# Sharing the softmax normalisation between the Vector engine and GpSimd, with one completion semaphore per engine

A Trainium2 kernel in raw Bass, reviewed for correctness before it was run.

## The reference

~~~python
import numpy as np
import jax
import jax.numpy as jnp
def _softmax(x, axis=-1):
    return jax.nn.softmax(x, axis=axis)
def _gelu(x):
    return jax.nn.gelu(x, approximate=True)
def _silu(x):
    return jax.nn.silu(x)
def _sigmoid(x):
    return jax.nn.sigmoid(x)
def _layernorm(x, axis=-1, eps=1e-05):
    m = jnp.mean(x, axis=axis, keepdims=True)
    v = jnp.var(x, axis=axis, keepdims=True)
    return (x - m) / jnp.sqrt(v + eps)
def _scatter_add(tgt, idx, src, axis=0):
    return tgt.at[idx].add(src)
def _segment_sum(src, seg, n):
    return jax.ops.segment_sum(src, seg, n)
kernel_name = 'mk_conv_seq_d1_conv_nchw256_r4_248427'
def setup_inputs(seed: int=0):
    np.random.seed(seed)
    _w = jnp.asarray
    def _rec_inputs():
        import jax
        import jax.numpy as jnp
        _gk = jax.random.key(seed)
        x = 7.22e-05 + 1 * jax.random.normal(jax.random.fold_in(_gk, 1), (8, 64, 16, 16), jnp.float32)
        return x
    x = _rec_inputs()
    def _L0_conv_setup():
        import jax, jax.numpy as jnp
        import numpy as np
        EPS = 1e-05
        GROUPS = 32
        def group_norm(x, w, b):
            B, C, H, W = x.shape
            g = GROUPS
            xr = x.reshape(B, g, C // g, H * W)
            mean = xr.mean(axis=(2, 3), keepdims=True)
            var = xr.var(axis=(2, 3), keepdims=True)
            h = ((xr - mean) / jnp.sqrt(var + EPS)).reshape(B, C, H, W)
            return h * w[None, :, None, None] + b[None, :, None, None]
        key = jax.random.key(seed)
        ks = jax.random.split(key, 7)
        B, C, H, W = (8, 64, 16, 16)
        d = C // 8
        x = jax.random.normal(ks[0], (B, C, H, W), dtype=jnp.float32)
        norm_w = 1.0 + 0.1 * jax.random.normal(ks[1], (C,), dtype=jnp.float32)
        norm_b = 0.1 * jax.random.normal(ks[2], (C,), dtype=jnp.float32)
        s = 1.0 / np.sqrt(C)
        Wq = jax.random.normal(ks[3], (d, C), dtype=jnp.float32) * s
        Wk = jax.random.normal(ks[4], (d, C), dtype=jnp.float32) * s
        Wv = jax.random.normal(ks[5], (C, C), dtype=jnp.float32) * s
        Wproj = jax.random.normal(ks[6], (C, C), dtype=jnp.float32) * s
        gamma = jnp.full((1,), 0.5, dtype=jnp.float32)
        return {'x': x, 'norm_w': norm_w, 'norm_b': norm_b, 'Wq': Wq, 'Wk': Wk, 'Wv': Wv, 'Wproj': Wproj, 'gamma': gamma}
    _L0_conv_all = _L0_conv_setup()
    _L0_conv_in = {k: v for k, v in _L0_conv_all.items() if k in ('norm_w', 'norm_b', 'Wq', 'Wk', 'Wv', 'Wproj', 'gamma')}
    del _L0_conv_all
    return {'x': x, 'L0_conv_norm_w': _L0_conv_in['norm_w'], 'L0_conv_norm_b': _L0_conv_in['norm_b'], 'L0_conv_Wq': _L0_conv_in['Wq'], 'L0_conv_Wk': _L0_conv_in['Wk'], 'L0_conv_Wv': _L0_conv_in['Wv'], 'L0_conv_Wproj': _L0_conv_in['Wproj'], 'L0_conv_gamma': _L0_conv_in['gamma']}
def reference(x, L0_conv_norm_w, L0_conv_norm_b, L0_conv_Wq, L0_conv_Wk, L0_conv_Wv, L0_conv_Wproj, L0_conv_gamma):
    import jax
    import jax.numpy as jnp
    def _L0_conv_ref(x, norm_w, norm_b, Wq, Wk, Wv, Wproj, gamma):
        import jax, jax.numpy as jnp
        import numpy as np
        EPS = 1e-05
        GROUPS = 32
        def group_norm(x, w, b):
            B, C, H, W = x.shape
            g = GROUPS
            xr = x.reshape(B, g, C // g, H * W)
            mean = xr.mean(axis=(2, 3), keepdims=True)
            var = xr.var(axis=(2, 3), keepdims=True)
            h = ((xr - mean) / jnp.sqrt(var + EPS)).reshape(B, C, H, W)
            return h * w[None, :, None, None] + b[None, :, None, None]
        B, C, H, W = x.shape
        N = H * W
        h = group_norm(x, norm_w, norm_b)
        hf = h.reshape(B, C, N)
        d = Wq.shape[0]
        q = jnp.einsum('dc,bcn->bnd', Wq, hf)
        k = jnp.einsum('dc,bcn->bdn', Wk, hf)
        v = jnp.einsum('oc,bcn->bno', Wv, hf)
        scale = d ** (-0.5)
        attn = jax.nn.softmax(jnp.einsum('bnd,bdm->bnm', q, k) * scale, axis=-1)
        out = jnp.einsum('bnm,bmo->bno', attn, v)
        out = out.transpose(0, 2, 1).reshape(B, C, H, W)
        proj = jnp.einsum('oc,bchw->bohw', Wproj, out)
        return x + gamma[0] * proj
    def _gn(v, G=32, eps=1e-05):
        B_, C_, H_, W_ = v.shape
        g = v.reshape(B_, G, C_ // G, H_, W_)
        m = jnp.mean(g, axis=(2, 3, 4), keepdims=True)
        s = jnp.var(g, axis=(2, 3, 4), keepdims=True)
        return ((g - m) / jnp.sqrt(s + eps)).reshape(v.shape)
    def _ln_c(v, eps=1e-06):
        m = jnp.mean(v, axis=1, keepdims=True)
        s = jnp.var(v, axis=1, keepdims=True)
        return (v - m) / jnp.sqrt(s + eps)
    def _ln_t(v, eps=1e-05):
        m = jnp.mean(v, axis=-1, keepdims=True)
        s = jnp.var(v, axis=-1, keepdims=True)
        return (v - m) / jnp.sqrt(s + eps)
    def _to_tokens(v):
        B_, C_, H_, W_ = v.shape
        return v.reshape(B_, C_, H_ * W_).transpose(0, 2, 1)
    def _from_tokens(t, like):
        B_, C_, H_, W_ = like.shape
        return t.transpose(0, 2, 1).reshape(B_, C_, H_, W_)
    x = _L0_conv_ref(x, L0_conv_norm_w, L0_conv_norm_b, L0_conv_Wq, L0_conv_Wk, L0_conv_Wv, L0_conv_Wproj, L0_conv_gamma)
    return x
_drawn_inputs = setup_inputs
def setup_inputs(seed=0):
    import zlib
    import numpy as np
    out = dict(_drawn_inputs(seed))
    spreads = {}
    factors = {'L0_conv_norm_w': 2.878}
    for name, (base, spread) in spreads.items():
        noise = np.random.default_rng([zlib.crc32(name.encode()), seed]).standard_normal(out[name].shape)
        drawn = base * np.exp(spread * noise) if base else spread * noise
        out[name] = jnp.asarray(drawn.astype(out[name].dtype))
    for name, factor in factors.items():
        out[name] = (out[name] * factor).astype(out[name].dtype)
    return out
~~~

## The kernel before

This version passed the check below.

~~~python
from contextlib import ExitStack
import concourse.bass as bass
from concourse import mybir
ALU = mybir.AluOpType
ACT = mybir.ActivationFunctionType
AX_X = mybir.AxisListType.X
F32 = mybir.dt.float32
F32R = mybir.dt.float32r
BF16 = mybir.dt.bfloat16
B, C, HH, WW = 8, 64, 16, 16
N = HH * WW
GROUPS = 32
CPG = C // GROUPS
D = C // 8
EPS = 1e-5
SCALE = float(D) ** -0.5
P = 128
PAIRS = B // 2
QUADS = B // 4
PARTS = 4
ROWS = PARTS * D
NH = N // P
NORM_W, NORM_B, GAMMA, QMASK, KMASK = range(5)
WQ = KMASK + 1
WK = WQ + 2 * ROWS
WV = WK + 2 * ROWS
WPROJ = WV + P
PACK_COLS = WPROJ + P
NORMED_BY_POOL = ()
COPIED_BY_DVE = (1,4)
WARM = (3968, 768, 896, 384)
def build_attention(nc, x, pack, out):
    x_pairs = x.rearrange("(j s) c n -> j (s c) n", s=2)
    out_pairs = out.rearrange("(j s) c n -> j (s c) n", s=2)
    with ExitStack() as ctx:
        def sb(name, shape, dt=F32):
            return ctx.enter_context(nc.sbuf_tensor(name, shape, dt))
        def bank(name):
            return ctx.enter_context(nc.psum_tensor(name, [P, 512], F32))
        def sem(name):
            return ctx.enter_context(nc.semaphore(name))
        X = sb("X", [P, PAIRS, N])
        par = sb("par", [P, PACK_COLS])
        zeros = sb("zeros", [P, 512], BF16)
        neg_half_g = sb("neg_half_g", [P, P])
        ident = sb("ident", [P, P])
        exponent = sb("exponent", [P, 2])
        warm_exp = sb("warm_exp", [P, 1])
        stats = sb("stats", [P, PAIRS, 6])
        mv = sb("mv", [P, PAIRS, 2])
        dev = sb("dev", [P, PAIRS])
        dev2 = sb("dev2", [P, PAIRS])
        var = sb("var", [P, PAIRS])
        neg_mean = sb("neg_mean", [P, PAIRS])
        rstd = sb("rstd", [P, PAIRS])
        mul = sb("mul", [P, PAIRS])
        XC = sb("XC", [P, PAIRS, N])
        H = sb("H", [P, PAIRS, N])
        WU = sb("WU", [P, P])
        QKhi = sb("QKhi", [P, QUADS, 2 * N], F32R)
        Qs = sb("Qs", [P, QUADS, N], F32R)
        Ks = sb("Ks", [P, QUADS, N], F32R)
        WQS = sb("WQS", [P, 2 * ROWS])
        U = sb("U", [P, PAIRS, NH, P])
        negmax = sb("negmax", [P, B, NH])
        den = sb("den", [P, B, NH])
        rec = sb("rec", [P, B, NH])
        E = sb("E", [P, B, NH, N])
        A = sb("A", [P, B, NH, N])
        AT = sb("AT", [P, B, NH, N])
        Y = sb("Y", [P, PAIRS, N])
        bank_t = [bank("t0"), bank("t1")]
        bank_q, bank_k = bank_t
        bank_s = [bank(f"s{i}") for i in range(4)]
        bank_u = bank("bank_u")
        bank_o = bank("bank_o")
        bank_gn = [bank_s[3], bank_s[2]]
        bank_m = bank_o
        last = PAIRS - 1
        outputs = [(p, slice(0, N), (bank_o, bank_u)[p % 2]) for p in range(last)]
        outputs += [(last, slice(0, P), bank_u), (last, slice(P, N), bank_o)]
        x_in = [sem(f"x_in{j}") for j in range(PAIRS)]
        par_in = sem("par_in")
        zeros_set, neg_g_set, ident_set = sem("zeros_set"), sem("neg_g_set"), sem("ident_set")
        exponent_set, wq_scaled, pool_chain = sem("exponent_set"), sem("wq_scaled"), sem("pool_chain")
        stats_done, mv_done, group_stats = sem("stats_done"), sem("mv_done"), sem("group_stats")
        dev_done, dev2_done, var_done, neg_mean_done = sem("dev_done"), sem("dev2_done"), sem("var_done"), sem("neg_mean_done")
        rstd_done, mul_done = sem("rstd_done"), sem("mul_done")
        center_even, center_odd = sem("center_even"), sem("center_odd")
        h_even, h_act = sem("h_even"), sem("h_act")
        wu_ready, wu_kept = sem("wu_ready"), sem("wu_kept")
        qk_ready, qk_high, qk_stacked = sem("qk_ready"), sem("qk_high"), sem("qk_stacked")
        u_ready, u_kept = sem("u_ready"), sem("u_kept")
        s_ready, max_done, exp_done = sem("s_ready"), sem("max_done"), sem("exp_done")
        rec_done, normed = sem("rec_done"), [sem("normed0"), sem("normed1")]
        turned, at_even, at_odd = sem("turned"), sem("at_even"), sem("at_odd")
        pv_ready = sem("pv_ready")
        y_done, y_out = sem("y_done"), sem("y_out")
        block = ctx.enter_context(nc.Block())
        @block.sync
        def _(sp):
            for j in (0, 2):
                sp.dma_start(X[:, j, :], x_pairs[j]).then_inc(x_in[j], 16)
            for j in range(last):
                sp.wait_ge(y_done, j + 1)
                sp.dma_start(out_pairs[j], Y[:, j, :]).then_inc(y_out, 16)
            for h in range(NH):
                tokens = slice(h * P, (h + 1) * P)
                sp.wait_ge(y_done, PAIRS + h)
                sp.dma_start(out_pairs[last][:, tokens], Y[:, last, tokens]).then_inc(y_out, 16)
            sp.wait_ge(y_out, 16 * (last + NH))
        @block.gpsimd
        def _(pool):
            nc.gpsimd.memset(ident[:], 0.0).then_inc(pool_chain, 1)
            nc.gpsimd.memset(neg_half_g[:], -1.0 / CPG).then_inc(pool_chain, 1)
            pool.wait_ge(pool_chain, 1)
            nc.gpsimd.affine_select(out=ident[:], in_=ident[:], compare_op=ALU.not_equal, fill=1.0, base=0,
                                    pattern=[[-1, P]], channel_multiplier=1).then_inc(ident_set, 1)
            blocks = neg_half_g[:].rearrange("p (g c) -> p g c", c=CPG)
            pool.wait_ge(pool_chain, 2)
            nc.gpsimd.affine_select(out=blocks, in_=blocks, compare_op=ALU.is_ge, fill=0.0, base=0,
                                    pattern=[[-CPG, P // CPG], [0, CPG]], channel_multiplier=1).then_inc(pool_chain, 1)
            pool.wait_ge(pool_chain, 3)
            nc.gpsimd.affine_select(out=blocks, in_=blocks, compare_op=ALU.is_ge, fill=0.0, base=CPG - 1,
                                    pattern=[[CPG, P // CPG], [0, CPG]], channel_multiplier=-1).then_inc(neg_g_set, 1)
            nc.gpsimd.memset(exponent[:], -0.5).then_inc(exponent_set, 1)
            pool.wait_ge(exponent_set, 1)
            for q in range(QUADS):
                two = slice(2 * q, 2 * q + 2)
                pool.wait_ge(var_done, q + 1)
                nc.gpsimd.tensor_tensor(rstd[:, two], var[:, two], exponent[:], ALU.pow).then_inc(rstd_done, 1)
                if q == 0:
                    pool.wait_ge(par_in, 16)
                    nc.gpsimd.tensor_scalar(WQS[:], par[:, WQ:WQ + 2 * ROWS], SCALE, None,
                                            ALU.mult).then_inc(wq_scaled, 1)
            pool.wait_ge(mul_done, 2)
            pool.wait_ge(center_even, 2)
            nc.gpsimd.tensor_scalar(H[:, 2, :], XC[:, 2, :], mul[:, 2:3], par[:, NORM_B:NORM_B + 1], ALU.mult,
                                    ALU.add).then_inc(h_even, 1)
            for b, h in NORMED_BY_POOL:
                pool.wait_ge(rec_done, b + 1)
                nc.gpsimd.tensor_scalar(A[:, b, h, :], E[:, b, h, :], rec[:, b, h:h + 1], None,
                                        ALU.mult).then_inc(normed[h], 1)
        @block.scalar
        def _(act):
            for j in (1, 3):
                act.dma_start(X[:, j, :], x_pairs[j]).then_inc(x_in[j], 16)
            act.dma_start(par[:], pack).then_inc(par_in, 16)
            act.wait_ge(zeros_set, 1)
            nc.scalar.activation(warm_exp[:], zeros[:, 0:1], ACT.Exp)
            def keep_high(q, t):
                act.wait_ge(qk_ready, 2 * q + t + 1)
                nc.scalar.copy(QKhi[:, q, t * N:(t + 1) * N], (bank_q, bank_k)[t][:, 0:N]).then_inc(qk_high, 1)
            def norm_odd(q):
                j = 2 * q + 1
                act.wait_ge(mul_done, q + 1)
                act.wait_ge(center_odd, q + 1)
                act.wait_ge(par_in, 16)
                nc.scalar.activation(H[:, j, :], XC[:, j, :], ACT.Identity, bias=par[:, NORM_B:NORM_B + 1],
                                     scale=mul[:, j:j + 1]).then_inc(h_act, 1)
            def center(q):
                j = 2 * q + 1
                act.wait_ge(x_in[j], 16)
                act.wait_ge(neg_mean_done, q + 1)
                nc.scalar.activation(XC[:, j, :], X[:, j, :], ACT.Identity,
                                     bias=neg_mean[:, j:j + 1]).then_inc(center_odd, 1)
            def keep_u(q):
                act.wait_ge(u_ready, q + 1)
                nc.scalar.copy(U[:, 2 * q:2 * q + 2, :, :].rearrange("p j h c -> p (j h c)"), bank_u[:]).then_inc(u_kept, 1)
            def exps(b):
                act.wait_ge(max_done, b + 1)
                for h in range(NH):
                    nc.scalar.activation(E[:, b, h, :], bank_s[b % 4][:, h * N:(h + 1) * N], ACT.Exp,
                                         bias=negmax[:, b, h:h + 1], accum_out=den[:, b, h:h + 1]).then_inc(exp_done, 1)
            def keep_turned(b):
                act.wait_ge(turned, b + 1)
                nc.scalar.copy(AT[:, b, :, :].rearrange("p m n -> p (m n)"),
                               bank_t[b % 2][:]).then_inc((at_even, at_odd)[b % 2], 1)
            def keep_wu():
                act.wait_ge(wu_ready, 1)
                nc.scalar.activation(WU[:], bank_m[:, 0:P], ACT.Copy,
                                     scale=par[:, GAMMA:GAMMA + 1]).then_inc(wu_kept, 1)
            center(0)
            keep_wu()
            norm_odd(0)
            center(1)
            keep_high(0, 0)
            keep_high(0, 1)
            norm_odd(1)
            keep_u(0)
            exps(0)
            exps(1)
            keep_u(1)
            for b in range(2, B):
                exps(b)
                if b - 2 not in COPIED_BY_DVE:
                    keep_turned(b - 2)
            keep_turned(B - 2)
        @block.vector
        def _(dve):
            nc.vector.memset(zeros[:], 0.0).then_inc(zeros_set, 1)
            def channel_stats(j):
                dve.wait_ge(x_in[j], 16)
                nc.vector.bn_stats(stats[:, j, :], X[:, j, :]).then_inc(stats_done, 1)
            def channel_mean_var(j):
                dve.wait_ge(stats_done, j + 1)
                nc.vector.bn_aggr(mv[:, j, :], stats[:, j, :]).then_inc(mv_done, 1)
            def of_quad(q):
                return slice(2 * q, 2 * q + 2), bank_gn[q][:, 0:4].rearrange("p (j t) -> p t j", t=2)
            def group_deviation(q):
                two, neg = of_quad(q)
                dve.wait_ge(group_stats, q + 1)
                nc.vector.tensor_tensor(dev[:, two], neg[:, 0, :], mv[:, two, 0], ALU.add).then_inc(dev_done, 1)
                nc.vector.tensor_copy(neg_mean[:, two], neg[:, 0, :]).then_inc(neg_mean_done, 1)
                dve.wait_ge(dev_done, q + 1)
                nc.vector.tensor_tensor(dev2[:, two], dev[:, two], dev[:, two], ALU.mult).then_inc(dev2_done, 1)
            def group_var(q):
                two, neg = of_quad(q)
                dve.wait_ge(dev2_done, q + 1)
                nc.vector.scalar_tensor_tensor(out=var[:, two], in0=dev2[:, two], scalar=EPS, in1=neg[:, 1, :],
                                               op0=ALU.add, op1=ALU.subtract).then_inc(var_done, 1)
            def center(q):
                j = 2 * q
                dve.wait_ge(neg_mean_done, q + 1)
                nc.vector.tensor_scalar(XC[:, j, :], X[:, j, :], neg_mean[:, j:j + 1], None,
                                        ALU.add).then_inc(center_even, 1)
            def factor(q):
                two = slice(2 * q, 2 * q + 2)
                if q == 0:
                    dve.wait_ge(par_in, 16)
                dve.wait_ge(rstd_done, q + 1)
                nc.vector.tensor_scalar(mul[:, two], rstd[:, two], par[:, NORM_W:NORM_W + 1], None,
                                        ALU.mult).then_inc(mul_done, 1)
            def norm_first():
                dve.wait_ge(center_even, 1)
                dve.wait_ge(mul_done, 1)
                nc.vector.tensor_scalar(H[:, 0, :], XC[:, 0, :], mul[:, 0:1], par[:, NORM_B:NORM_B + 1], ALU.mult,
                                        ALU.add).then_inc(h_even, 1)
            def keep_high(q, t):
                dve.wait_ge(qk_ready, 2 * q + t + 1)
                nc.vector.tensor_copy(QKhi[:, q, t * N:(t + 1) * N], (bank_q, bank_k)[t][:, 0:N]).then_inc(qk_high, 1)
            def stack(q, t):
                dst, src, mask = ((Qs, bank_q, QMASK), (Ks, bank_k, KMASK))[t]
                dve.wait_ge(qk_high, 2 * q + t + 1)
                nc.vector.scalar_tensor_tensor(out=dst[:, q, :], in0=QKhi[:, q, t * N:(t + 1) * N].bitcast(F32),
                                               scalar=par[:, mask:mask + 1], in1=src[:, 0:N],
                                               op0=ALU.mult, op1=ALU.add).then_inc(qk_stacked, 1)
            def row_max(b):
                dve.wait_ge(s_ready, b + 1)
                nc.vector.tensor_reduce(negmax[:, b, :], bank_s[b % 4][:].rearrange("p (h m) -> p h m", h=NH),
                                        AX_X, ALU.max, negate=True).then_inc(max_done, 1)
            def reciprocal(b):
                dve.wait_ge(exp_done, NH * (b + 1))
                nc.vector.reciprocal(rec[:, b, :], den[:, b, :]).then_inc(rec_done, 1)
            def normalize(b):
                dve.wait_ge(rec_done, b + 1)
                for h in range(NH):
                    if (b, h) not in NORMED_BY_POOL:
                        nc.vector.tensor_scalar(A[:, b, h, :], E[:, b, h, :], rec[:, b, h:h + 1], None,
                                                ALU.mult).then_inc(normed[h], 1)
            def keep_turned(b):
                dve.wait_ge(turned, b + 1)
                nc.vector.tensor_copy(AT[:, b, :, :].rearrange("p m n -> p (m n)"), bank_t[b % 2][:]).then_inc((at_even, at_odd)[b % 2], 1)
            def residual(n):
                p, tokens, bank = outputs[n]
                dve.wait_ge(pv_ready, n + 1)
                nc.vector.tensor_tensor(Y[:, p, tokens], bank[:, tokens], X[:, p, tokens],
                                        ALU.add).then_inc(y_done, 1)
            channel_stats(0)
            channel_stats(1)
            channel_mean_var(0)
            channel_mean_var(1)
            channel_stats(2)
            group_deviation(0)
            group_var(0)
            center(0)
            channel_stats(3)
            channel_mean_var(2)
            channel_mean_var(3)
            factor(0)
            norm_first()
            group_deviation(1)
            group_var(1)
            center(1)
            factor(1)
            stack(0, 0)
            stack(0, 1)
            row_max(0)
            row_max(1)
            keep_high(1, 0)
            keep_high(1, 1)
            stack(1, 0)
            stack(1, 1)
            for b in range(B):
                reciprocal(b)
                if b + 2 < B:
                    row_max(b + 2)
                normalize(b)
                if b - 1 in COPIED_BY_DVE:
                    keep_turned(b - 1)
                if b % 2 == 1 and b >= 5:
                    residual(b // 2 - 2)
            keep_turned(B - 1)
            residual(last - 1)
            for h in range(NH):
                residual(last + h)
        @block.tensor
        def _(pe):
            pe.wait_ge(zeros_set, 1)
            def keep_warm(stage, bank):
                left = WARM[stage]
                while left > 0:
                    n = min(left, 512)
                    nc.tensor.matmul(bank[:, 0:n], zeros[:, 0:P], zeros[:, 0:n], start=True, stop=True)
                    left -= n
            def weights_u():
                pe.wait_ge(par_in, 16)
                nc.tensor.matmul(bank_m[:, 0:P], par[:, WV:WV + P], par[:, WPROJ:WPROJ + P], start=True,
                                 stop=True).then_inc(wu_ready, 1)
            def group_stats_of(q):
                if q == 0:
                    pe.wait_ge(neg_g_set, 1)
                pe.wait_ge(mv_done, 2 * q + 2)
                nc.tensor.matmul(bank_gn[q][:, 0:4], neg_half_g[:],
                                 mv[:, 2 * q:2 * q + 2, :].rearrange("p j t -> p (j t)"), start=True,
                                 stop=True).then_inc(group_stats, 1)
            def project_qk(q):
                if q == 0:
                    pe.wait_ge(wq_scaled, 1)
                pe.wait_ge(h_even, q + 1)
                pe.wait_ge(h_act, q + 1)
                if q >= 1:
                    pe.wait_ge(qk_stacked, 2 * q)
                for dst, w in ((bank_q, WQS[:]), (bank_k, par[:, WK:WK + 2 * ROWS])):
                    for i, j in enumerate((2 * q, 2 * q + 1)):
                        mm = nc.tensor.matmul(dst[2 * ROWS * i:2 * ROWS * (i + 1), 0:N], w, H[:, j, :], start=True, stop=True)
                    mm.then_inc(qk_ready, 1)
            def project_u(q):
                if q == 0:
                    pe.wait_ge(wu_kept, 1)
                else:
                    pe.wait_ge(u_kept, q)
                for i, j in enumerate((2 * q, 2 * q + 1)):
                    for h in range(NH):
                        k = (i * NH + h) * P
                        mm = nc.tensor.matmul(bank_u[:, k:k + P], H[:, j, h * P:(h + 1) * P], WU[:], start=True,
                                              stop=True)
                mm.then_inc(u_ready, 1)
            def scores_by_query(p):
                if p % 2 == 0:
                    pe.wait_ge(qk_stacked, p + 2)
                for b in (2 * p, 2 * p + 1):
                    if p >= 2:
                        pe.wait_ge(exp_done, NH * (b - 3))
                    r = ROWS * (b % 4)
                    for h in range(NH):
                        mm = nc.tensor.matmul(bank_s[b % 4][:, h * N:(h + 1) * N],
                                              Qs[r:r + ROWS, b // 4, h * P:(h + 1) * P], Ks[r:r + ROWS, b // 4, :],
                                              start=True, stop=True)
                    mm.then_inc(s_ready, 1)
            def turn_attention(b):
                if b == 0:
                    pe.wait_ge(ident_set, 1)
                    pe.wait_ge(qk_stacked, 2 * QUADS)
                if b >= 2:
                    pe.wait_ge((at_even, at_odd)[b % 2], b // 2)
                for h in range(NH):
                    pe.wait_ge(normed[h], b + 1)
                    for m in range(NH):
                        mm = nc.tensor.transpose(bank_t[b % 2][:, m * N + h * P:m * N + (h + 1) * P],
                                                 A[:, b, h, m * P:(m + 1) * P], ident[:])
                mm.then_inc(turned, 1)
            def weigh_values(n):
                p, tokens, bank = outputs[n]
                pe.wait_ge(at_even, p + 1)
                pe.wait_ge(at_odd, p + 1)
                if p % 2 == 0:
                    pe.wait_ge(u_kept, p // 2 + 1)
                if n == 0:
                    pe.wait_ge(wu_kept, 1)
                if n == 1:
                    pe.wait_ge(u_kept, QUADS)
                if n >= 2:
                    pe.wait_ge(y_done, n - 1)
                for m in range(NH):
                    for i in range(2):
                        mm = nc.tensor.matmul(bank[i * C:(i + 1) * C, tokens], U[:, p, m, i * C:(i + 1) * C],
                                              AT[:, 2 * p + i, m, tokens], start=(m == 0), stop=(m == NH - 1))
                mm.then_inc(pv_ready, 1)
            keep_warm(0, bank_s[0])
            group_stats_of(0)
            keep_warm(1, bank_s[0])
            weights_u()
            keep_warm(2, bank_s[0])
            group_stats_of(1)
            keep_warm(3, bank_s[0])
            project_qk(0)
            project_u(0)
            scores_by_query(0)
            project_qk(1)
            project_u(1)
            scores_by_query(1)
            for p in range(PAIRS):
                if p + 2 < PAIRS:
                    scores_by_query(p + 2)
                turn_attention(2 * p)
                if p == last:
                    turn_attention(2 * p + 1)
                if p >= 1:
                    weigh_values(p - 1)
                if p < last:
                    turn_attention(2 * p + 1)
            for h in range(NH):
                weigh_values(last + h)
def pack_parameters(norm_w, norm_b, Wq, Wk, Wv, Wproj, gamma, np):
    pack = np.zeros((P, PACK_COLS), np.float32)
    part = (np.arange(P) % ROWS) // D
    pack[:, QMASK] = np.where(part >= 2, -1.0, 0.0)
    pack[:, KMASK] = np.where(part % 2 == 1, -1.0, 0.0)
    for s in range(2):
        rows = slice(s * C, (s + 1) * C)
        pack[rows, NORM_W], pack[rows, NORM_B] = norm_w, norm_b
        for part in range(PARTS):
            k = s * ROWS + part * D
            pack[rows, WQ + k:WQ + k + D] = Wq.T
            pack[rows, WK + k:WK + k + D] = Wk.T
        pack[rows, WV + s * C:WV + (s + 1) * C] = Wv
        pack[rows, WPROJ + s * C:WPROJ + (s + 1) * C] = Wproj.T
    pack[:, GAMMA] = gamma[0]
    return pack
def kernel(x, L0_conv_norm_w, L0_conv_norm_b, L0_conv_Wq, L0_conv_Wk, L0_conv_Wv, L0_conv_Wproj, L0_conv_gamma):
    import numpy as np
    import concourse.bacc as bacc
    from concourse.bass_utils import run_bass_kernel_spmd
    x = np.ascontiguousarray(x).reshape(B, C, N)
    pack = pack_parameters(*(np.asarray(v) for v in (L0_conv_norm_w, L0_conv_norm_b, L0_conv_Wq, L0_conv_Wk,
                                                      L0_conv_Wv, L0_conv_Wproj, L0_conv_gamma)), np)
    nc = bacc.Bacc("TRN2", target_bir_lowering=False, num_devices=1)
    arrays = {"x_dram": x, "pack_dram": pack}
    args = [nc.dram_tensor(name, v.shape, F32, kind="ExternalInput").ap() for name, v in arrays.items()]
    out = nc.dram_tensor("out_dram", (B, C, N), F32, kind="ExternalOutput").ap()
    build_attention(nc, *args, out)
    got = run_bass_kernel_spmd(nc, [arrays], core_ids=[0])
    return got.results[0]["out_dram"].reshape(B, C, HH, WW)
~~~

## The change

The change takes load off the Vector engine in the attention loop. Three of the sixteen multiplications of a probability half by its reciprocal row sum, those for (1,1), (3,1) and (5,1), move to GpSimd. Each engine counts its finished halves on its own semaphore. The TensorEngine finds the count to wait for from the half's position in that engine's list, just before transposing it.

~~~diff
--- before.py
+++ after.py
@@ -25,9 +25,10 @@
 WK = WQ + 2 * ROWS
 WV = WK + 2 * ROWS
 WPROJ = WV + P
 PACK_COLS = WPROJ + P
-NORMED_BY_POOL = ()
+NORMED_BY_POOL = ((1,1),(3,1),(5,1))
+NORMED_BY_DVE = [(b, h) for b in range(B) for h in range(NH) if (b, h) not in NORMED_BY_POOL]
 COPIED_BY_DVE = (1,4)
 WARM = (3968, 768, 896, 384)
 def build_attention(nc, x, pack, out):
     x_pairs = x.rearrange("(j s) c n -> j (s c) n", s=2)
@@ -91,9 +92,9 @@
         wu_ready, wu_kept = sem("wu_ready"), sem("wu_kept")
         qk_ready, qk_high, qk_stacked = sem("qk_ready"), sem("qk_high"), sem("qk_stacked")
         u_ready, u_kept = sem("u_ready"), sem("u_kept")
         s_ready, max_done, exp_done = sem("s_ready"), sem("max_done"), sem("exp_done")
-        rec_done, normed = sem("rec_done"), [sem("normed0"), sem("normed1")]
+        rec_done, normed_dve, normed_pool = sem("rec_done"), sem("normed_dve"), sem("normed_pool")
         turned, at_even, at_odd = sem("turned"), sem("at_even"), sem("at_odd")
         pv_ready = sem("pv_ready")
         y_done, y_out = sem("y_done"), sem("y_out")
         block = ctx.enter_context(nc.Block())
@@ -139,9 +140,9 @@
                                     ALU.add).then_inc(h_even, 1)
             for b, h in NORMED_BY_POOL:
                 pool.wait_ge(rec_done, b + 1)
                 nc.gpsimd.tensor_scalar(A[:, b, h, :], E[:, b, h, :], rec[:, b, h:h + 1], None,
-                                        ALU.mult).then_inc(normed[h], 1)
+                                        ALU.mult).then_inc(normed_pool, 1)
         @block.scalar
         def _(act):
             for j in (1, 3):
                 act.dma_start(X[:, j, :], x_pairs[j]).then_inc(x_in[j], 16)
@@ -256,9 +257,9 @@
                 dve.wait_ge(rec_done, b + 1)
                 for h in range(NH):
                     if (b, h) not in NORMED_BY_POOL:
                         nc.vector.tensor_scalar(A[:, b, h, :], E[:, b, h, :], rec[:, b, h:h + 1], None,
-                                                ALU.mult).then_inc(normed[h], 1)
+                                                ALU.mult).then_inc(normed_dve, 1)
             def keep_turned(b):
                 dve.wait_ge(turned, b + 1)
                 nc.vector.tensor_copy(AT[:, b, :, :].rearrange("p m n -> p (m n)"), bank_t[b % 2][:]).then_inc((at_even, at_odd)[b % 2], 1)
             def residual(n):
@@ -364,9 +365,12 @@
                     pe.wait_ge(qk_stacked, 2 * QUADS)
                 if b >= 2:
                     pe.wait_ge((at_even, at_odd)[b % 2], b // 2)
                 for h in range(NH):
-                    pe.wait_ge(normed[h], b + 1)
+                    if (b, h) in NORMED_BY_POOL:
+                        pe.wait_ge(normed_pool, NORMED_BY_POOL.index((b, h)) + 1)
+                    else:
+                        pe.wait_ge(normed_dve, NORMED_BY_DVE.index((b, h)) + 1)
                     for m in range(NH):
                         mm = nc.tensor.transpose(bank_t[b % 2][:, m * N + h * P:m * N + (h + 1) * P],
                                                  A[:, b, h, m * P:(m + 1) * P], ident[:])
                 mm.then_inc(turned, 1)
~~~

## The check

The check is the build for the chip, then a run in the instruction-level simulator with its race detector on. The run must end, and the outputs must be finite and agree with the reference within bounds. The ways it can end:

A. it passes
B. a data race: two accesses to the same memory (SBUF, PSUM or DRAM) that nothing orders, a PSUM bank conflict among them
C. a semaphore race: a wait that different increments can meet, or an increment or clear that is not ordered with a wait and can change what the wait sees
D. deadlock or hang: instructions wait on each other for ever, whether the build finds the cycle, the simulator stops, or the run times out
E. NaN or inf turns up in an output or on the way
F. wrong values: finite, but they differ from the reference by more than the check allows
G. a read of memory that was never written or still holds another tile's data, or an access out of bounds
H. the build refuses the kernel: no space, an operand or instruction that the hardware rules do not allow, or a check of the builder such as low-precision accumulation
I. the chip stops the program with an error

## The review, before the run

**Counts on the new semaphores.** `NORMED_BY_DVE` enumerates b, then h, without the Pool entries: (0,0), (0,1), (1,0), (2,0), (2,1), (3,0), (4,0), (4,1), (5,0), (6,0), (6,1), (7,0), (7,1). That is 13 entries. `normalize(b)` runs for b = 0..7 with h inside and the same exclusion, so the n-th increment of `normed_dve` belongs to the n-th entry.

GpSimd walks `NORMED_BY_POOL` in tuple order, so (1,1), (3,1), (5,1) give 1, 2, 3. In `turn_attention`, b=1 waits for dve 3 and pool 1. b=3 waits for dve 6 and pool 2. b=5 waits for dve 9 and pool 3. b=7 waits for dve 12 and 13. Every wait names exactly its producer.

**Mixed increments.** One engine alone increments each new semaphore. A shared `normed[1]` would have let a Vector increment for a later b stand in for a slow GpSimd one; the split removes that. `at_even` and `at_odd` still take increments from two engines. Their copies stay ordered because `turn_attention(b)` waits for `b // 2` earlier copies before the next `turned` can be raised.

**Operands of the GpSimd multiply.** `rec` is written by the Vector reciprocal and guarded by `pool.wait_ge(rec_done, b + 1)`, with values 2, 4, 6. `E` is written by ScalarE. The reciprocal waited on `exp_done` at `NH * (b + 1)`, so `rec_done` also carries both exponentials of that batch. Later reciprocals write other columns of `rec`.

**Output and reuse.** `A` and `E` have separate storage for every (b, h), so no slot is reused. GpSimd and VectorE write disjoint ranges of `A`. All operands are in SBUF; GpSimd touches no PSUM.

**Ordering that the old wait supplied.** Vector `(b,0)` still follows `reciprocal(b)` and `row_max(b + 2)`, so PE loses only the moved multiply, which `normed_pool` covers. PSUM reuse is unchanged: scores wait on `exp_done`, transposes on `at_even`/`at_odd`, and value products on `y_done`.

**Deadlock.** The tightest chain is on VectorE at b=2: `keep_turned(1)` waits for `turned` 2. That needs `turn_attention(1)`, hence Pool's (1,1), hence `rec_done` 2, issued at b=1. Before it PE needs scores 4 and 5, gated by `exp_done` 2 and 4, already available.

At b=5, `keep_turned(4)` needs turns 3 and 4. Turn 3 needs `rec_done` 4 and `at_odd` 1; turn 4 needs `at_even` 2 from ScalarE's copy of batch 2. Turn 5 needs `rec_done` 6, raised before the b=5 copy. Turn 7 needs `at_odd` 3, from ScalarE's copy of batch 5. GpSimd's earlier work depends on `var_done`, `mul_done` and `center_even`, all raised before the attention loop. No cycle exists.

**Build and legality.** The GpSimd form (fp32, a `[P,1]` pointer scalar, second scalar `None`) combines forms already used for `H[:, 2, :]` and `WQS`. The total semaphore count is the same. The comprehension uses `B`, `NH` and `NORMED_BY_POOL`, all defined above it.

**Numerics.** The same fp32 multiply runs on the same operands, on another engine. No input is uninitialised.

**Timing.** The Trainium skill's SBUF page says GpSimd and a two-port Vector instruction lock each other out of the shared port pair. This can delay a half, but every consumer waits by semaphore.

The place that deserves the least trust is the pairing of list positions with issue order. It would break if either loop were reordered; as written, both agree.

Chances: A 93%, B 2%, C 2%, D 1%, E 0.3%, F 0.7%, G 0.3%, H 0.5%, I 0.2%.

Forecast: A

## The result

The version passed the check.

## An earlier try

An earlier version of this change failed with a semaphore race:

~~~text
SemaphoreRace: PE (I-360) waits for semaphore $136 normed1 >= 2, which can be met by Pool (I-89) (incremented it to 2) and also by DVE (I-239) (incremented it to 3): on hardware the wait may pass after either.
~~~

From that version to this one:

~~~diff
--- before.py
+++ after.py
@@ -27,6 +27,7 @@
 WPROJ = WV + P
 PACK_COLS = WPROJ + P
 NORMED_BY_POOL = ((1,1),(3,1),(5,1))
+NORMED_BY_DVE = [(b, h) for b in range(B) for h in range(NH) if (b, h) not in NORMED_BY_POOL]
 COPIED_BY_DVE = (1,4)
 WARM = (3968, 768, 896, 384)
 def build_attention(nc, x, pack, out):
@@ -92,7 +93,7 @@
         qk_ready, qk_high, qk_stacked = sem("qk_ready"), sem("qk_high"), sem("qk_stacked")
         u_ready, u_kept = sem("u_ready"), sem("u_kept")
         s_ready, max_done, exp_done = sem("s_ready"), sem("max_done"), sem("exp_done")
-        rec_done, normed = sem("rec_done"), [sem("normed0"), sem("normed1")]
+        rec_done, normed_dve, normed_pool = sem("rec_done"), sem("normed_dve"), sem("normed_pool")
         turned, at_even, at_odd = sem("turned"), sem("at_even"), sem("at_odd")
         pv_ready = sem("pv_ready")
         y_done, y_out = sem("y_done"), sem("y_out")
@@ -140,7 +141,7 @@
             for b, h in NORMED_BY_POOL:
                 pool.wait_ge(rec_done, b + 1)
                 nc.gpsimd.tensor_scalar(A[:, b, h, :], E[:, b, h, :], rec[:, b, h:h + 1], None,
-                                        ALU.mult).then_inc(normed[h], 1)
+                                        ALU.mult).then_inc(normed_pool, 1)
         @block.scalar
         def _(act):
             for j in (1, 3):
@@ -257,7 +258,7 @@
                 for h in range(NH):
                     if (b, h) not in NORMED_BY_POOL:
                         nc.vector.tensor_scalar(A[:, b, h, :], E[:, b, h, :], rec[:, b, h:h + 1], None,
-                                                ALU.mult).then_inc(normed[h], 1)
+                                                ALU.mult).then_inc(normed_dve, 1)
             def keep_turned(b):
                 dve.wait_ge(turned, b + 1)
                 nc.vector.tensor_copy(AT[:, b, :, :].rearrange("p m n -> p (m n)"), bank_t[b % 2][:]).then_inc((at_even, at_odd)[b % 2], 1)
@@ -365,7 +366,10 @@
                 if b >= 2:
                     pe.wait_ge((at_even, at_odd)[b % 2], b // 2)
                 for h in range(NH):
-                    pe.wait_ge(normed[h], b + 1)
+                    if (b, h) in NORMED_BY_POOL:
+                        pe.wait_ge(normed_pool, NORMED_BY_POOL.index((b, h)) + 1)
+                    else:
+                        pe.wait_ge(normed_dve, NORMED_BY_DVE.index((b, h)) + 1)
                     for m in range(NH):
                         mm = nc.tensor.transpose(bank_t[b % 2][:, m * N + h * P:m * N + (h + 1) * P],
                                                  A[:, b, h, m * P:(m + 1) * P], ident[:])
~~~

## Why

**What the earlier try shows.** That version moved the same three multiplications but kept `.then_inc(normed[h], 1)` on both engines and `pe.wait_ge(normed[h], b + 1)` on PE. The tool stopped it: the wait `normed1 >= 2` "can be met by Pool (I-89) (incremented it to 2) and also by DVE (I-239) (incremented it to 3)".

A value of 2 is `b + 1` for b=1, so the wait is for (1,1). In that run Vector's (0,1) made the count 1 and Pool's (1,1) made it 2. The next increment, to 3, was Vector's second one for h=1, which is (2,1).

Nothing makes (2,1) wait for (1,1). Trip b=2 on Vector runs `reciprocal(2)`, `row_max(4)` and `normalize(2)`, and only then `keep_turned(1)`, which waits for `turned` 2. If Pool is late, (0,1) and (2,1) already make 2, and PE would transpose `A[:, 1, 1, :]` before it is written. The waits for (3,1) and (5,1) look open to the same substitution from the code; the message names only the first.

**Why this version holds.** The diff between the two tries touches only semaphores, the waits on them and the list `NORMED_BY_DVE`, so that is what removes the race.
- `normed_dve` is incremented by Vector alone and `normed_pool` by GpSimd alone. Each engine works through its queue first in, first out, so a count of n means the first n entries of that engine's list.
- GpSimd's loop runs over `NORMED_BY_POOL` itself, and the wait uses `NORMED_BY_POOL.index((b, h)) + 1`. The positions cannot disagree.
- `NORMED_BY_DVE` lists b, then h, with the filter that `normalize` applies. It has 13 entries: b=1 waits for 3, b=3 for 6, b=5 for 9, and b=7 for 12 and 13.

**The inputs of the moved multiply.** `pool.wait_ge(rec_done, b + 1)` covers `rec`. The reciprocal itself waited for `dve.wait_ge(exp_done, NH * (b + 1))`, so it covers `E` too. `A` has its own storage for each (b, h), so no late write meets a reuse.

**The semaphores that still have two incrementing engines.** There are four, none touched by the change. `h_even` takes one increment from Vector and one from GpSimd; GpSimd's waits for `mul_done` 2, which Vector raises after `norm_first()`. `qk_high` takes two from ScalarE and then two from Vector; Vector's wait for `qk_ready` 3 and 4, which PE raises after `qk_stacked` 2, and that needs both of ScalarE's. `at_even` and `at_odd` take increments from ScalarE and Vector. They stay safe because a later copy cannot start before PE has seen the earlier one: `pe.wait_ge((at_even, at_odd)[b % 2], b // 2)` comes before the transposes that raise `turned`.

**Slips that would have broken it (not run).**
- Keeping `b + 1` on `normed_dve` would let (7,1) pass at 8, which is the increment of (4,1).
- Keeping `b + 1` on `normed_pool` would make PE in `turn_attention(1)` wait for Pool's second increment. Pool's (3,1) needs `rec_done` 4. On Vector, `reciprocal(3)` stands after `keep_turned(1)`, which needs `turned` 2, and PE raises that only after its own wait. That is a deadlock.

**Not settled.** The earlier run stopped on the race report, so no wrong output is shown. Nothing shown says whether moving the three multiplications saves time.

## On a chip

The pass leaves open how GpSimd and Vector slow each other on a chip: the Trainium skill's page on SBUF says a GpSimd instruction and a Vector instruction in a two-port mode exclude each other for their whole length. By the code this can delay work but cannot let PE read a half early, since PE waits for each one by its own count; whether the change gains time rests on nothing shown.

## The review in hindsight

The forecast was right. The deciding step was "One engine alone increments each new semaphore", with the remark that a shared `normed[1]` "would have let a Vector increment for a later b stand in for a slow GpSimd one". The earlier try failed with a report of that race. The list of 13 entries checked against the waits closed the other half, since one incrementing engine per semaphore is not enough if the numbers are wrong.

One gap is real but harmless. The deadlock walk at b=5 names the turns but skips `weigh_values(0)`, which PE runs between turn 2 and turn 3. It needs `at_even` 1, `at_odd` 1 and U and WU kept. The copy of batch 0 follows `exps(2)` on ScalarE and that of batch 1 sits in trip b=2 on Vector, and neither depends on the b=5 copy, so the conclusion stands.

## What to carry to other kernels

When part of a loop's work moves to a second engine, look at every semaphore that both now increment: unless something orders the increments, a count then says how many pieces are done, not which. Give each engine its own semaphore and recompute each wait as the position in that engine's issue order, because the old trip number may no longer fit. For a semaphore that keeps two incrementing engines, check what orders the increments against the waits; for `at_even` here, a later increment cannot happen until the waiter has seen the earlier one.
